# A change to a kernel

A Trainium2 kernel in raw Bass. Each change is traced through the code before it is run; then its result is given, and at the end why.

## The reference

~~~python
import numpy as np
import jax
import jax.numpy as jnp
def _softmax(x, axis=-1):
    return jax.nn.softmax(x, axis=axis)
def _gelu(x):
    return jax.nn.gelu(x, approximate=True)
def _silu(x):
    return jax.nn.silu(x)
def _sigmoid(x):
    return jax.nn.sigmoid(x)
def _layernorm(x, axis=-1, eps=1e-05):
    m = jnp.mean(x, axis=axis, keepdims=True)
    v = jnp.var(x, axis=axis, keepdims=True)
    return (x - m) / jnp.sqrt(v + eps)
def _scatter_add(tgt, idx, src, axis=0):
    return tgt.at[idx].add(src)
def _segment_sum(src, seg, n):
    return jax.ops.segment_sum(src, seg, n)
kernel_name = 'mk_adj_resnorm_d1_adj_r2_59a106'
def setup_inputs(seed: int=0):
    np.random.seed(seed)
    _w = jnp.asarray
    def _rec_inputs():
        import jax
        import jax.numpy as jnp
        _gk = jax.random.key(seed)
        x = -0.000929 + 1 * jax.random.normal(jax.random.fold_in(_gk, 1), (8192, 64), jnp.float32)
        _a = jax.random.bernoulli(jax.random.fold_in(_gk, 2), 0.000488281, (8192, 8192))
        _a = jnp.logical_or(_a, jnp.swapaxes(_a, -1, -2))
        _a = jnp.logical_or(_a, jnp.eye(8192, dtype=bool))
        _af = _a.astype(jnp.float32)
        _af = _af * jax.random.uniform(jax.random.fold_in(_gk, 3), (8192, 8192), jnp.float32, 0.05, 6.10351e-05)
        adj = _af
        return (x, adj)
    x, adj = _rec_inputs()
    def _L0_gnn_setup():
        import jax, jax.numpy as jnp
        import numpy as np
        N, D = (8192, 64)
        key = jax.random.key(seed)
        k1, k2, k3, k4 = jax.random.split(key, 4)
        X = jax.random.normal(k1, (N, D), dtype=jnp.float32)
        A_hat = jax.random.uniform(k2, (N, N), dtype=jnp.float32) / N
        w = jax.random.uniform(k3, (N,), dtype=jnp.float32)
        W_agg = jax.random.normal(k4, (D, D), dtype=jnp.float32) * (1.0 / np.sqrt(D))
        return {'X': X, 'A_hat': A_hat, 'w': w, 'W_agg': W_agg}
    _L0_gnn_all = _L0_gnn_setup()
    _L0_gnn_in = {k: v for k, v in _L0_gnn_all.items() if k in ('w', 'W_agg')}
    del _L0_gnn_all
    return {'x': x, 'adj': adj, 'L0_gnn_w': _L0_gnn_in['w'], 'L0_gnn_W_agg': _L0_gnn_in['W_agg']}
def reference(x, adj, L0_gnn_w, L0_gnn_W_agg):
    import jax
    import jax.numpy as jnp
    def _L0_gnn_ref(X, A_hat, w, W_agg):
        import jax, jax.numpy as jnp
        import numpy as np
        N, D = (8192, 64)
        agg = A_hat @ (X @ W_agg)
        aggregated_term = w[:, None] * jax.nn.relu(agg)
        residual_term = (1.0 - w)[:, None] * X
        return aggregated_term + residual_term
    x = _layernorm(x + _L0_gnn_ref(x, adj, L0_gnn_w, L0_gnn_W_agg), axis=-1)
    return x
_drawn_inputs = setup_inputs
def setup_inputs(seed=0):
    import zlib
    import numpy as np
    out = dict(_drawn_inputs(seed))
    spreads = {}
    factors = {}
    for name, (base, spread) in spreads.items():
        noise = np.random.default_rng([zlib.crc32(name.encode()), seed]).standard_normal(out[name].shape)
        drawn = base * np.exp(spread * noise) if base else spread * noise
        out[name] = jnp.asarray(drawn.astype(out[name].dtype))
    for name, factor in factors.items():
        out[name] = (out[name] * factor).astype(out[name].dtype)
    return out
~~~

## The kernel

This version passes the check below.

~~~python
import concourse.bass as bass
from concourse import mybir
from contextlib import ExitStack
P = 128
D = 64
EPS = 1e-5
HALVES = 1
MAIN_SLOTS = 4
MID_SLOTS = 3
LAST_SLOTS = 1
SUB = 64
MAIN_LOADS = (22, 22, 20)
MID_LOADS = (16, 12, 12, 8, 8, 4, 2, 2)
LAST_LOADS = (10, 12, 12, 10, 7, 5, 4, 2, 2)
def gnn_residual_layernorm(nc, x, adj_main, adj_mid, adj_last, w, w_agg, out):
    fp32 = mybir.dt.float32
    ALU = mybir.AluOpType
    ACT = mybir.ActivationFunctionType
    AX = mybir.AxisListType
    T = x.shape[0] // P
    G = adj_main.shape[0]
    MID, LAST = G, G + 1
    MID_T0 = G * MAIN_SLOTS
    LAST_T0 = MID_T0 + MID_SLOTS
    COLS, MID_COLS = MAIN_SLOTS * P, MID_SLOTS * P
    C = len(MAIN_LOADS)
    SLOT = max(MAIN_LOADS) * COLS
    LAST_AT = T * MID_COLS
    assert SUB == T == sum(MAIN_LOADS) == sum(MID_LOADS) == sum(LAST_LOADS) and LAST_T0 + LAST_SLOTS == T
    assert LAST_AT + T * P <= C * SLOT and LAST_AT > (C - 1) * SLOT
    DVE_PRE = 2
    DVE_GROUP, VAR_STEP = 7, 6
    LAST_STEP0 = DVE_PRE + LAST * DVE_GROUP
    LAST_VAR_STEP = 4
    ctx = ExitStack()
    with ctx:
        def sb(name, shape):
            return ctx.enter_context(nc.sbuf_tensor(name, shape, fp32))
        def psum(name, shape):
            return ctx.enter_context(nc.psum_tensor(name, shape, fp32))
        def sem(name):
            return ctx.enter_context(nc.semaphore(name))
        ring = sb("ring", [P, C * SLOT])
        x_sb = sb("x_sb", [P, T, D])
        res = sb("res", [P, T, D])
        w_sb = sb("w_sb", [P, T])
        two_minus_w = sb("two_minus_w", [P, T])
        wagg2 = sb("wagg2", [P, D])
        eps = sb("eps", [P, 1])
        aggT = sb("aggT", [P, COLS])
        y = sb("y", [P, MAIN_SLOTS, D])
        sq = sb("sq", [P, MAIN_SLOTS, D])
        rowsum = sb("rowsum", [P, MAIN_SLOTS])
        varsum = sb("varsum", [P, MAIN_SLOTS])
        std = sb("std", [P, MAIN_SLOTS])
        rstd = sb("rstd", [P, MAIN_SLOTS])
        y_last = sb("y_last", [P, D])
        rstd_last = sb("rstd_last", [P, 1])
        std_last = sb("std_last", [P, 1])
        stats = sb("stats", [P, 6])
        mv = sb("mv", [P, 2])
        bank = psum("bank", [P, 8, 512])
        acc = bank[:, 0]
        mid_acc = bank[:, 1, 0:MID_COLS]
        last_acc = bank[:, 2, 0:P]
        rows_ps = bank[:, 3, 0:MAIN_SLOTS * D]
        mid_rows = bank[:, 4, 0:MID_SLOTS * D]
        last_rows = bank[:, 5, 0:D]
        loaded = [sem(f"loaded{c}") for c in range(C)]
        mid_loaded = [sem(f"mid_loaded{k}") for k in range(len(MID_LOADS))]
        last_loaded = [sem(f"last_loaded{k}") for k in range(len(LAST_LOADS))]
        slot_free = sem("slot_free")
        x_in, w_in, wagg_in = sem("x_in"), sem("w_in"), sem("wagg_in")
        eps_ready = sem("eps_ready")
        mid_done, last_done = sem("mid_done"), sem("last_done")
        agg_copied = sem("agg_copied")
        rows_done = sem("rows_done")
        dve_step = sem("dve_step")
        std_ready = sem("std_ready")
        out_ready = sem("out_ready")
        stored = sem("stored")
        out_rows = out.rearrange("(p t) d -> p t d", p=P)
        block = ctx.enter_context(nc.Block())
        @block.sync
        def _(sp):
            sp.dma_start(x_sb[:], x.rearrange("(p t) d -> p t d", p=P)).then_inc(x_in, 16)
            sp.dma_start(w_sb[:], w.rearrange("(p t) -> p t", p=P)).then_inc(w_in, 16)
            def main_load(c, load):
                j, n = sum(MAIN_LOADS[:c]), MAIN_LOADS[c]
                sp.dma_start(ring[:, c * SLOT:c * SLOT + n * COLS], load[:, :, j:j + n].rearrange("o q s n -> (o q) (s n)")
                             ).then_inc(loaded[c], 16)
            for c in range(C):
                main_load(c, adj_main[0:1, 0])
            with sp.Fori(1, G) as g:
                for c in range(C):
                    sp.wait_ge(slot_free, g * C + (c + 1 - C))
                    main_load(c, adj_main[bass.ds(g, 1), 0])
            j, freed = 0, 0
            for k, n in enumerate(MID_LOADS):
                while freed * SLOT < (j + n) * MID_COLS:
                    freed += 1
                    sp.wait_ge(slot_free, (G - 1) * C + freed)
                sp.dma_start(ring[:, j * MID_COLS:(j + n) * MID_COLS],
                             adj_mid[0, :, j:j + n].rearrange("q s n -> q (s n)")).then_inc(mid_loaded[k], 16)
                j += n
            sp.wait_ge(slot_free, G * C)
            j = 0
            for k, n in enumerate(LAST_LOADS):
                sp.dma_start(ring[:, LAST_AT + j * P:LAST_AT + (j + n) * P],
                             adj_last[:, j:j + n].rearrange("q s n -> q (s n)")).then_inc(last_loaded[k], 16)
                j += n
            sp.wait_ge(out_ready, LAST)
            sp.dma_start(out_rows[:, 0:LAST_T0], res[:, 0:LAST_T0]).then_inc(stored, 16)
        @block.gpsimd
        def _(pool):
            nc.gpsimd.memset(eps[:], EPS).then_inc(eps_ready, 1)
        @block.tensor
        def _(pe):
            pe.wait_ge(x_in, 16)
            pe.wait_ge(wagg_in, 32)
            def contract(into, at, cols, j0, n):
                for s in range(n):
                    j = j0 + s
                    last = nc.tensor.matmul(into[j % 2 * D:(j % 2 + 1) * D, 0:cols], x_sb[:, j],
                                            ring[:, at + s * cols:at + (s + 1) * cols], start=j < 2, stop=j >= T - 2)
                return last
            def turn_back(rows, n, copied):
                pe.wait_ge(agg_copied, copied)
                for i in range(n):
                    last = nc.tensor.matmul(rows[:, i * D:(i + 1) * D], aggT[:, i * P:(i + 1) * P], wagg2[:], start=True, stop=True)
                last.then_inc(rows_done, 1)
            with pe.Fori(0, G) as g:
                for c in range(C):
                    pe.wait_ge(loaded[c], g * 16 + 16)
                    contract(acc, c * SLOT, COLS, sum(MAIN_LOADS[:c]), MAIN_LOADS[c]).then_inc(slot_free, 1)
                pe.wait_ge(dve_step, g * DVE_GROUP + DVE_PRE)
                turn_back(rows_ps, MAIN_SLOTS, g + 1)
            j = 0
            for k, n in enumerate(MID_LOADS):
                pe.wait_ge(mid_loaded[k], 16)
                last = contract(mid_acc, j * MID_COLS, MID_COLS, j, n)
                j += n
            last.then_inc(mid_done, 1)
            turn_back(mid_rows, MID_SLOTS, MID + 1)
            j = 0
            for k, n in enumerate(LAST_LOADS):
                pe.wait_ge(last_loaded[k], 16)
                last = contract(last_acc, LAST_AT + j * P, P, j, n)
                j += n
            last.then_inc(last_done, 1)
            turn_back(last_rows, LAST_SLOTS, LAST + 1)
        @block.scalar
        def _(act):
            for h in range(2):
                act.dma_start(wagg2[h * D:(h + 1) * D, :], w_agg).then_inc(wagg_in, 16)
            nc.scalar.preload_act_table_set("sqrt_and_others")
            act.wait_ge(eps_ready, 1)
            def std_of(out_std, var, scale, var_step):
                act.wait_ge(dve_step, var_step)
                nc.scalar.activation(out_std, var, ACT.Sqrt, bias=eps[:, 0:1], scale=scale).then_inc(std_ready, 1)
            with act.Fori(0, G) as g:
                act.wait_ge(slot_free, g * C + C)
                nc.scalar.copy(aggT[:], acc).then_inc(agg_copied, 1)
                std_of(std[:], varsum[:], 1.0 / D, g * DVE_GROUP + (DVE_PRE + VAR_STEP))
                act.wait_ge(out_ready, g + 1)
            act.wait_ge(mid_done, 1)
            nc.scalar.copy(aggT[:, 0:MID_COLS], mid_acc).then_inc(agg_copied, 1)
            std_of(std[:, 0:MID_SLOTS], varsum[:, 0:MID_SLOTS], 1.0 / D, MID * DVE_GROUP + (DVE_PRE + VAR_STEP))
            act.wait_ge(last_done, 1)
            nc.scalar.copy(aggT[:, 0:P], last_acc).then_inc(agg_copied, 1)
            std_of(std_last[:], mv[:, 1:2], 1.0, LAST_STEP0 + LAST_VAR_STEP)
            act.wait_ge(out_ready, LAST + 1)
            act.dma_start(out_rows[:, LAST_T0:T], res[:, LAST_T0:T]).then_inc(stored, 16)
            act.wait_ge(stored, 2 * 16)
        @block.vector
        def _(dve):
            def step(instruction, count):
                instruction.then_inc(dve_step, 1)
                dve.wait_ge(dve_step, count)
            def over_row(v):
                return v.rearrange("p (n o) -> p n o", o=1).to_broadcast([P, v.shape[1], D])
            dve.wait_ge(w_in, 16)
            step(nc.vector.tensor_scalar(two_minus_w[:], w_sb[:], -1.0, 2.0, ALU.mult, ALU.add), 1)
            dve.wait_ge(x_in, 16)
            step(nc.vector.tensor_tensor(res[:], x_sb[:], over_row(two_minus_w[:]), ALU.mult), DVE_PRE)
            def normalise(g, t0, n, base):
                v, s, residual = y[:, 0:n], sq[:, 0:n], res[:, bass.ds(t0, n)]
                step(nc.vector.tensor_tensor(v, v, residual, ALU.add), base + 2)
                step(nc.vector.tensor_reduce(rowsum[:, 0:n], v, AX.X, ALU.add), base + 3)
                step(nc.vector.scalar_tensor_tensor(out=v, in0=over_row(rowsum[:, 0:n]), scalar=-1.0 / D, in1=v,
                                                    op0=ALU.mult, op1=ALU.add), base + 4)
                step(nc.vector.tensor_tensor(s, v, v, ALU.mult), base + 5)
                step(nc.vector.tensor_reduce(varsum[:, 0:n], s, AX.X, ALU.add), base + VAR_STEP)
                dve.wait_ge(std_ready, g + 1)
                step(nc.vector.reciprocal(rstd[:, 0:n], std[:, 0:n]), base + DVE_GROUP)
                nc.vector.tensor_tensor(residual, v, over_row(rstd[:, 0:n]), ALU.mult).then_inc(out_ready, 1)
            def weigh(rows, t0, n, base):
                step(nc.vector.scalar_tensor_tensor(out=y[:, 0:n], in0=rows.rearrange("p (n d) -> p n d", d=D), scalar=0.0,
                                                    in1=over_row(w_sb[:, bass.ds(t0, n)]), op0=ALU.max, op1=ALU.mult), base + 1)
            with dve.Fori(0, G) as g:
                base = g * DVE_GROUP + DVE_PRE
                dve.wait_ge(rows_done, g + 1)
                weigh(rows_ps, g * MAIN_SLOTS, MAIN_SLOTS, base)
                normalise(g, g * MAIN_SLOTS, MAIN_SLOTS, base)
            base = MID * DVE_GROUP + DVE_PRE
            dve.wait_ge(rows_done, MID + 1)
            weigh(mid_rows, MID_T0, MID_SLOTS, base)
            normalise(MID, MID_T0, MID_SLOTS, base)
            v, t = y_last[:], LAST_T0
            dve.wait_ge(rows_done, LAST + 1)
            step(nc.vector.tensor_scalar(v, last_rows, 0.0, w_sb[:, t:t + 1], ALU.max, ALU.mult), LAST_STEP0 + 1)
            step(nc.vector.tensor_tensor(v, v, res[:, t], ALU.add), LAST_STEP0 + 2)
            step(nc.vector.bn_stats(stats[:], v), LAST_STEP0 + 3)
            step(nc.vector.bn_aggr(mv[:], stats[:]), LAST_STEP0 + LAST_VAR_STEP)
            dve.wait_ge(std_ready, LAST + 1)
            step(nc.vector.reciprocal(rstd_last[:], std_last[:]), LAST_STEP0 + 5)
            nc.vector.tensor_scalar(res[:, t], v, mv[:, 0:1], rstd_last[:, 0:1], ALU.subtract, ALU.mult).then_inc(out_ready, 1)
def kernel(x, adj, L0_gnn_w, L0_gnn_W_agg):
    import numpy as np
    import concourse.bacc as bacc
    from concourse.bass_utils import run_bass_kernel_spmd
    n = x.shape[0]
    t = n // P
    c = t // SUB
    g = (t - MID_SLOTS - LAST_SLOTS) // MAIN_SLOTS
    mid_t0 = g * MAIN_SLOTS
    last_t0 = mid_t0 + MID_SLOTS
    a = np.asarray(adj).reshape(P, t, P, t)
    main = a[:, :mid_t0].reshape(P, g, MAIN_SLOTS // HALVES, HALVES, P, c, SUB).transpose(1, 5, 4, 6, 3, 2, 0)
    mid = a[:, mid_t0:last_t0].reshape(P, MID_SLOTS // HALVES, HALVES, P, c, SUB).transpose(4, 3, 5, 2, 1, 0)
    last = a[:, last_t0:].reshape(P, LAST_SLOTS // HALVES, HALVES, P, t).transpose(3, 4, 2, 1, 0)
    arrays = {
        "x_dram": np.ascontiguousarray(x),
        "adj_main_dram": np.ascontiguousarray(main).reshape(g, c, P, SUB, MAIN_SLOTS * P),
        "adj_mid_dram": np.ascontiguousarray(mid).reshape(c, P, SUB, MID_SLOTS * P),
        "adj_last_dram": np.ascontiguousarray(last).reshape(P, t, LAST_SLOTS * P),
        "w_dram": np.ascontiguousarray(L0_gnn_w),
        "w_agg_dram": np.ascontiguousarray(L0_gnn_W_agg),
    }
    nc = bacc.Bacc("TRN2", target_bir_lowering=False, num_devices=1)
    args = [nc.dram_tensor(name, v.shape, mybir.dt.from_np(v.dtype), kind="ExternalInput").ap() for name, v in arrays.items()]
    out = nc.dram_tensor("out_dram", x.shape, mybir.dt.float32, kind="ExternalOutput").ap()
    gnn_residual_layernorm(nc, *args, out)
    r = run_bass_kernel_spmd(nc, [arrays], core_ids=[0])
    return r.results[0]["out_dram"]
~~~

## The check

Each version is built for the chip and then run in the instruction-level simulator with its race detector on. The run must end, and the outputs must be finite and agree with the reference within bounds. A version can fail by a data race, a semaphore race, a deadlock, NaN or inf, wrong values, a read of memory that it has not written, or a refusal by the build. The simulator fills memory that was never written with NaN and refuses most reads of bytes that still belong to an earlier tile.

## Change 1, to the kernel above

~~~diff
--- before.py
+++ after.py
@@ -6,32 +6,28 @@
 EPS = 1e-5
 HALVES = 1
 MAIN_SLOTS = 4
-MID_SLOTS = 3
-LAST_SLOTS = 1
+MID_SLOTS = 4
+LAST_SLOTS = 4
 SUB = 64
-MAIN_LOADS = (22, 22, 20)
-MID_LOADS = (16, 12, 12, 8, 8, 4, 2, 2)
-LAST_LOADS = (10, 12, 12, 10, 7, 5, 4, 2, 2)
+LOADS = (22, 22, 20)
+LAST_PIECES = (8, 4, 4, 2, 1, 1)
 def gnn_residual_layernorm(nc, x, adj_main, adj_mid, adj_last, w, w_agg, out):
     fp32 = mybir.dt.float32
     ALU = mybir.AluOpType
     ACT = mybir.ActivationFunctionType
     AX = mybir.AxisListType
     T = x.shape[0] // P
-    G = adj_main.shape[0]
-    MID, LAST = G, G + 1
-    MID_T0 = G * MAIN_SLOTS
-    LAST_T0 = MID_T0 + MID_SLOTS
-    COLS, MID_COLS = MAIN_SLOTS * P, MID_SLOTS * P
-    C = len(MAIN_LOADS)
-    SLOT = max(MAIN_LOADS) * COLS
-    LAST_AT = T * MID_COLS
-    assert SUB == T == sum(MAIN_LOADS) == sum(MID_LOADS) == sum(LAST_LOADS) and LAST_T0 + LAST_SLOTS == T
-    assert LAST_AT + T * P <= C * SLOT and LAST_AT > (C - 1) * SLOT
+    MAIN = adj_main.shape[0]
+    G = MAIN + 2
+    LAST_T0 = T - LAST_SLOTS
+    COLS = MAIN_SLOTS * P
+    C = len(LOADS)
+    SLOT = max(LOADS) * COLS
+    ACT_TILES = 2
+    assert SUB == T == sum(LOADS) and sum(LAST_PIECES) == LOADS[-1] and G * MAIN_SLOTS == T == 64
+    assert MID_SLOTS == LAST_SLOTS == MAIN_SLOTS
     DVE_PRE = 2
     DVE_GROUP, VAR_STEP = 7, 6
-    LAST_STEP0 = DVE_PRE + LAST * DVE_GROUP
-    LAST_VAR_STEP = 4
     ctx = ExitStack()
     with ctx:
         def sb(name, shape):
@@ -46,7 +42,7 @@
         w_sb = sb("w_sb", [P, T])
         two_minus_w = sb("two_minus_w", [P, T])
         wagg2 = sb("wagg2", [P, D])
-        eps = sb("eps", [P, 1])
+        eps, ones = sb("eps", [P, 1]), sb("ones", [P, len(LAST_PIECES) - 1])
         aggT = sb("aggT", [P, COLS])
         y = sb("y", [P, MAIN_SLOTS, D])
         sq = sb("sq", [P, MAIN_SLOTS, D])
@@ -54,26 +50,15 @@
         varsum = sb("varsum", [P, MAIN_SLOTS])
         std = sb("std", [P, MAIN_SLOTS])
         rstd = sb("rstd", [P, MAIN_SLOTS])
-        y_last = sb("y_last", [P, D])
-        rstd_last = sb("rstd_last", [P, 1])
-        std_last = sb("std_last", [P, 1])
-        stats = sb("stats", [P, 6])
-        mv = sb("mv", [P, 2])
         bank = psum("bank", [P, 8, 512])
         acc = bank[:, 0]
-        mid_acc = bank[:, 1, 0:MID_COLS]
-        last_acc = bank[:, 2, 0:P]
-        rows_ps = bank[:, 3, 0:MAIN_SLOTS * D]
-        mid_rows = bank[:, 4, 0:MID_SLOTS * D]
-        last_rows = bank[:, 5, 0:D]
+        rows_ps = bank[:, 1, 0:MAIN_SLOTS * D]
         loaded = [sem(f"loaded{c}") for c in range(C)]
-        mid_loaded = [sem(f"mid_loaded{k}") for k in range(len(MID_LOADS))]
-        last_loaded = [sem(f"last_loaded{k}") for k in range(len(LAST_LOADS))]
+        piece_loaded = [sem(f"piece_loaded{k}") for k in range(1, len(LAST_PIECES))]
         slot_free = sem("slot_free")
         x_in, w_in, wagg_in = sem("x_in"), sem("w_in"), sem("wagg_in")
         eps_ready = sem("eps_ready")
-        mid_done, last_done = sem("mid_done"), sem("last_done")
-        agg_copied = sem("agg_copied")
+        act_copied, dve_copied = sem("act_copied"), sem("dve_copied")
         rows_done = sem("rows_done")
         dve_step = sem("dve_step")
         std_ready = sem("std_ready")
@@ -85,91 +70,79 @@
         def _(sp):
             sp.dma_start(x_sb[:], x.rearrange("(p t) d -> p t d", p=P)).then_inc(x_in, 16)
             sp.dma_start(w_sb[:], w.rearrange("(p t) -> p t", p=P)).then_inc(w_in, 16)
-            def main_load(c, load):
-                j, n = sum(MAIN_LOADS[:c]), MAIN_LOADS[c]
-                sp.dma_start(ring[:, c * SLOT:c * SLOT + n * COLS], load[:, :, j:j + n].rearrange("o q s n -> (o q) (s n)")
+            def load(c, group):
+                j, n = sum(LOADS[:c]), LOADS[c]
+                sp.dma_start(ring[:, c * SLOT:c * SLOT + n * COLS], group[:, :, j:j + n].rearrange("o q s n -> (o q) (s n)")
                              ).then_inc(loaded[c], 16)
             for c in range(C):
-                main_load(c, adj_main[0:1, 0])
-            with sp.Fori(1, G) as g:
+                load(c, adj_main[0:1, 0])
+            with sp.Fori(1, MAIN) as g:
                 for c in range(C):
                     sp.wait_ge(slot_free, g * C + (c + 1 - C))
-                    main_load(c, adj_main[bass.ds(g, 1), 0])
-            j, freed = 0, 0
-            for k, n in enumerate(MID_LOADS):
-                while freed * SLOT < (j + n) * MID_COLS:
-                    freed += 1
-                    sp.wait_ge(slot_free, (G - 1) * C + freed)
-                sp.dma_start(ring[:, j * MID_COLS:(j + n) * MID_COLS],
-                             adj_mid[0, :, j:j + n].rearrange("q s n -> q (s n)")).then_inc(mid_loaded[k], 16)
-                j += n
-            sp.wait_ge(slot_free, G * C)
-            j = 0
-            for k, n in enumerate(LAST_LOADS):
-                sp.dma_start(ring[:, LAST_AT + j * P:LAST_AT + (j + n) * P],
-                             adj_last[:, j:j + n].rearrange("q s n -> q (s n)")).then_inc(last_loaded[k], 16)
-                j += n
-            sp.wait_ge(out_ready, LAST)
+                    load(c, adj_main[bass.ds(g, 1), 0])
+            for c in range(C):
+                sp.wait_ge(slot_free, MAIN * C + (c + 1 - C))
+                load(c, adj_mid[0:1])
+            last = adj_last.rearrange("(o q) s n -> o q s n", o=1)
+            for c in range(C - 1):
+                sp.wait_ge(slot_free, (MAIN + 1) * C + (c + 1 - C))
+                load(c, last)
+            sp.wait_ge(slot_free, (MAIN + 1) * C)
+            j, at = sum(LOADS[:-1]), (C - 1) * SLOT
+            for k, n in enumerate(LAST_PIECES):
+                sp.dma_start(ring[:, at:at + n * COLS], adj_last[:, j:j + n].rearrange("q s n -> q (s n)")
+                             ).then_inc(piece_loaded[k - 1] if k else loaded[C - 1], 16)
+                j, at = j + n, at + n * COLS
+            sp.wait_ge(out_ready, G - 1)
             sp.dma_start(out_rows[:, 0:LAST_T0], res[:, 0:LAST_T0]).then_inc(stored, 16)
         @block.gpsimd
         def _(pool):
             nc.gpsimd.memset(eps[:], EPS).then_inc(eps_ready, 1)
+            for k, piece in enumerate(piece_loaded):
+                nc.gpsimd.memset(ones[:, k:k + 1], 1.0).then_inc(piece, 1)
         @block.tensor
         def _(pe):
-            pe.wait_ge(x_in, 16)
-            pe.wait_ge(wagg_in, 32)
-            def contract(into, at, cols, j0, n):
+            def contract(at, j0, n):
                 for s in range(n):
                     j = j0 + s
-                    last = nc.tensor.matmul(into[j % 2 * D:(j % 2 + 1) * D, 0:cols], x_sb[:, j],
-                                            ring[:, at + s * cols:at + (s + 1) * cols], start=j < 2, stop=j >= T - 2)
+                    last = nc.tensor.matmul(acc[j % 2 * D:(j % 2 + 1) * D], x_sb[:, j],
+                                            ring[:, at + s * COLS:at + (s + 1) * COLS], start=j < 2, stop=j >= T - 2)
                 return last
-            def turn_back(rows, n, copied):
-                pe.wait_ge(agg_copied, copied)
-                for i in range(n):
-                    last = nc.tensor.matmul(rows[:, i * D:(i + 1) * D], aggT[:, i * P:(i + 1) * P], wagg2[:], start=True, stop=True)
+            with pe.Fori(0, G) as g:
+                pe.wait_ge(x_in, 16)
+                pe.wait_ge(wagg_in, 32)
+                for c in range(C - 1):
+                    pe.wait_ge(loaded[c], g * 16 + 16)
+                    contract(c * SLOT, sum(LOADS[:c]), LOADS[c]).then_inc(slot_free, 1)
+                pe.wait_ge(loaded[C - 1], g * 16 + 16)
+                j, at = sum(LOADS[:-1]), (C - 1) * SLOT
+                for k, n in enumerate(LAST_PIECES):
+                    if k:
+                        pe.wait_ge(piece_loaded[k - 1], (g + 1) // G * 16 + 1)
+                    last = contract(at, j, n)
+                    j, at = j + n, at + n * COLS
+                last.then_inc(slot_free, 1)
+                pe.wait_ge(dve_step, g * DVE_GROUP + DVE_PRE)
+                for i in range(MAIN_SLOTS):
+                    if i < ACT_TILES:
+                        pe.wait_ge(act_copied, g * ACT_TILES + (i + 1))
+                    else:
+                        pe.wait_ge(dve_copied, g * (MAIN_SLOTS - ACT_TILES) + (i + 1 - ACT_TILES))
+                    last = nc.tensor.matmul(rows_ps[:, i * D:(i + 1) * D], aggT[:, i * P:(i + 1) * P], wagg2[:], start=True, stop=True)
                 last.then_inc(rows_done, 1)
-            with pe.Fori(0, G) as g:
-                for c in range(C):
-                    pe.wait_ge(loaded[c], g * 16 + 16)
-                    contract(acc, c * SLOT, COLS, sum(MAIN_LOADS[:c]), MAIN_LOADS[c]).then_inc(slot_free, 1)
-                pe.wait_ge(dve_step, g * DVE_GROUP + DVE_PRE)
-                turn_back(rows_ps, MAIN_SLOTS, g + 1)
-            j = 0
-            for k, n in enumerate(MID_LOADS):
-                pe.wait_ge(mid_loaded[k], 16)
-                last = contract(mid_acc, j * MID_COLS, MID_COLS, j, n)
-                j += n
-            last.then_inc(mid_done, 1)
-            turn_back(mid_rows, MID_SLOTS, MID + 1)
-            j = 0
-            for k, n in enumerate(LAST_LOADS):
-                pe.wait_ge(last_loaded[k], 16)
-                last = contract(last_acc, LAST_AT + j * P, P, j, n)
-                j += n
-            last.then_inc(last_done, 1)
-            turn_back(last_rows, LAST_SLOTS, LAST + 1)
         @block.scalar
         def _(act):
             for h in range(2):
                 act.dma_start(wagg2[h * D:(h + 1) * D, :], w_agg).then_inc(wagg_in, 16)
             nc.scalar.preload_act_table_set("sqrt_and_others")
             act.wait_ge(eps_ready, 1)
-            def std_of(out_std, var, scale, var_step):
-                act.wait_ge(dve_step, var_step)
-                nc.scalar.activation(out_std, var, ACT.Sqrt, bias=eps[:, 0:1], scale=scale).then_inc(std_ready, 1)
             with act.Fori(0, G) as g:
                 act.wait_ge(slot_free, g * C + C)
-                nc.scalar.copy(aggT[:], acc).then_inc(agg_copied, 1)
-                std_of(std[:], varsum[:], 1.0 / D, g * DVE_GROUP + (DVE_PRE + VAR_STEP))
+                for i in range(ACT_TILES):
+                    nc.scalar.copy(aggT[:, i * P:(i + 1) * P], acc[:, i * P:(i + 1) * P]).then_inc(act_copied, 1)
+                act.wait_ge(dve_step, g * DVE_GROUP + (DVE_PRE + VAR_STEP))
+                nc.scalar.activation(std[:], varsum[:], ACT.Sqrt, bias=eps[:, 0:1], scale=1.0 / D).then_inc(std_ready, 1)
                 act.wait_ge(out_ready, g + 1)
-            act.wait_ge(mid_done, 1)
-            nc.scalar.copy(aggT[:, 0:MID_COLS], mid_acc).then_inc(agg_copied, 1)
-            std_of(std[:, 0:MID_SLOTS], varsum[:, 0:MID_SLOTS], 1.0 / D, MID * DVE_GROUP + (DVE_PRE + VAR_STEP))
-            act.wait_ge(last_done, 1)
-            nc.scalar.copy(aggT[:, 0:P], last_acc).then_inc(agg_copied, 1)
-            std_of(std_last[:], mv[:, 1:2], 1.0, LAST_STEP0 + LAST_VAR_STEP)
-            act.wait_ge(out_ready, LAST + 1)
             act.dma_start(out_rows[:, LAST_T0:T], res[:, LAST_T0:T]).then_inc(stored, 16)
             act.wait_ge(stored, 2 * 16)
         @block.vector
@@ -183,38 +156,25 @@
             step(nc.vector.tensor_scalar(two_minus_w[:], w_sb[:], -1.0, 2.0, ALU.mult, ALU.add), 1)
             dve.wait_ge(x_in, 16)
             step(nc.vector.tensor_tensor(res[:], x_sb[:], over_row(two_minus_w[:]), ALU.mult), DVE_PRE)
-            def normalise(g, t0, n, base):
-                v, s, residual = y[:, 0:n], sq[:, 0:n], res[:, bass.ds(t0, n)]
-                step(nc.vector.tensor_tensor(v, v, residual, ALU.add), base + 2)
-                step(nc.vector.tensor_reduce(rowsum[:, 0:n], v, AX.X, ALU.add), base + 3)
-                step(nc.vector.scalar_tensor_tensor(out=v, in0=over_row(rowsum[:, 0:n]), scalar=-1.0 / D, in1=v,
-                                                    op0=ALU.mult, op1=ALU.add), base + 4)
-                step(nc.vector.tensor_tensor(s, v, v, ALU.mult), base + 5)
-                step(nc.vector.tensor_reduce(varsum[:, 0:n], s, AX.X, ALU.add), base + VAR_STEP)
-                dve.wait_ge(std_ready, g + 1)
-                step(nc.vector.reciprocal(rstd[:, 0:n], std[:, 0:n]), base + DVE_GROUP)
-                nc.vector.tensor_tensor(residual, v, over_row(rstd[:, 0:n]), ALU.mult).then_inc(out_ready, 1)
-            def weigh(rows, t0, n, base):
-                step(nc.vector.scalar_tensor_tensor(out=y[:, 0:n], in0=rows.rearrange("p (n d) -> p n d", d=D), scalar=0.0,
-                                                    in1=over_row(w_sb[:, bass.ds(t0, n)]), op0=ALU.max, op1=ALU.mult), base + 1)
             with dve.Fori(0, G) as g:
                 base = g * DVE_GROUP + DVE_PRE
+                residual = res[:, bass.ds(g * MAIN_SLOTS, MAIN_SLOTS)]
+                dve.wait_ge(slot_free, g * C + C)
+                for i in range(ACT_TILES, MAIN_SLOTS):
+                    nc.vector.tensor_copy(aggT[:, i * P:(i + 1) * P], acc[:, i * P:(i + 1) * P]).then_inc(dve_copied, 1)
                 dve.wait_ge(rows_done, g + 1)
-                weigh(rows_ps, g * MAIN_SLOTS, MAIN_SLOTS, base)
-                normalise(g, g * MAIN_SLOTS, MAIN_SLOTS, base)
-            base = MID * DVE_GROUP + DVE_PRE
-            dve.wait_ge(rows_done, MID + 1)
-            weigh(mid_rows, MID_T0, MID_SLOTS, base)
-            normalise(MID, MID_T0, MID_SLOTS, base)
-            v, t = y_last[:], LAST_T0
-            dve.wait_ge(rows_done, LAST + 1)
-            step(nc.vector.tensor_scalar(v, last_rows, 0.0, w_sb[:, t:t + 1], ALU.max, ALU.mult), LAST_STEP0 + 1)
-            step(nc.vector.tensor_tensor(v, v, res[:, t], ALU.add), LAST_STEP0 + 2)
-            step(nc.vector.bn_stats(stats[:], v), LAST_STEP0 + 3)
-            step(nc.vector.bn_aggr(mv[:], stats[:]), LAST_STEP0 + LAST_VAR_STEP)
-            dve.wait_ge(std_ready, LAST + 1)
-            step(nc.vector.reciprocal(rstd_last[:], std_last[:]), LAST_STEP0 + 5)
-            nc.vector.tensor_scalar(res[:, t], v, mv[:, 0:1], rstd_last[:, 0:1], ALU.subtract, ALU.mult).then_inc(out_ready, 1)
+                step(nc.vector.scalar_tensor_tensor(out=y[:], in0=rows_ps.rearrange("p (n d) -> p n d", d=D), scalar=0.0,
+                                                    in1=over_row(w_sb[:, bass.ds(g * MAIN_SLOTS, MAIN_SLOTS)]),
+                                                    op0=ALU.max, op1=ALU.mult), base + 1)
+                step(nc.vector.tensor_tensor(y[:], y[:], residual, ALU.add), base + 2)
+                step(nc.vector.tensor_reduce(rowsum[:], y[:], AX.X, ALU.add), base + 3)
+                step(nc.vector.scalar_tensor_tensor(out=y[:], in0=over_row(rowsum[:]), scalar=-1.0 / D, in1=y[:],
+                                                    op0=ALU.mult, op1=ALU.add), base + 4)
+                step(nc.vector.tensor_tensor(sq[:], y[:], y[:], ALU.mult), base + 5)
+                step(nc.vector.tensor_reduce(varsum[:], sq[:], AX.X, ALU.add), base + VAR_STEP)
+                dve.wait_ge(std_ready, g + 1)
+                step(nc.vector.reciprocal(rstd[:], std[:]), base + DVE_GROUP)
+                nc.vector.tensor_tensor(residual, y[:], over_row(rstd[:]), ALU.mult).then_inc(out_ready, 1)
 def kernel(x, adj, L0_gnn_w, L0_gnn_W_agg):
     import numpy as np
     import concourse.bacc as bacc
~~~

### Trace

1. The hunks in order.
 - Constants: `MID_SLOTS = LAST_SLOTS = 4`, one `LOADS = (22, 22, 20)`, `LAST_PIECES = (8, 4, 4, 2, 1, 1)`. `MAIN = adj_main.shape[0]`, `G = MAIN + 2`, `ACT_TILES = 2`.
 - Buffers: new `ones` [128, 5]; `y_last`, `rstd_last`, `std_last`, `stats`, `mv` removed.
 - PSUM: `acc` stays bank 0, `rows_ps` moves to bank 1, the other accumulators go.
 - Semaphores: five `piece_loaded`; `act_copied` and `dve_copied` replace `agg_copied`; `mid_done`, `last_done` and the mid and last load semaphores go.
 - Sync: every group loads through three ring slots; the last group's third slot comes in six pieces.
 - GpSimd: five memsets of `ones`, each adding 1 to a `piece_loaded`.
 - TensorE: one loop of G trips; x and w_agg waits move inside; per-tile copy waits.
 - ScalarE: copies tiles 0 and 1 of `acc`. VectorE: copies tiles 2 and 3, then runs the former group body for all groups.

2. Shapes. On the host t = 64, so g = (64 - 4 - 4) // 4 = 14. MAIN = 14, G = 16, and G * 4 = 64 meets the assert. `adj_mid` is [1, 128, 64, 512] and `adj_last` is [128, 64, 512]. `adj_mid[0:1]` and `adj_last.rearrange("(o q) s n -> o q s n", o=1)` both give the four dimensions that `load` slices. 8+4+4+2+1+1 = 20 = `LOADS[-1]`. The ring is 3 * 22 * 512 * 4 = 135168 bytes per partition, unchanged; with x and res at 16 KiB each the total is far below 208 KiB.

3. Does a load overwrite a ring slot still in use? At g = 1, c = 0 the wait is 3 - 2 = 1, the first release of group 0. At g = 13, c = 2 it is 39, the release of group 12's third slot. For mid, c = 0 waits for 42 - 2 = 40 = 13*3 + 1. For last, c = 0 waits for 45 - 2 = 43 = 14*3 + 1, and the pieces wait for 45. Each `slot_free` increment sits on the last matmul of its slot, and the Trainium skill page on TensorE says matmuls complete in program order. The waits cover reuse.

4. Can PE read a slot before it lands? `loaded[c]` needs g*16 + 16; trip 0 needs 16, trip 7 needs 128, trip 15 needs 256. Sixteen loads exist per slot, piece 0 counting as the last for `loaded[2]` through `piece_loaded[k - 1] if k else loaded[C - 1]`. A later load on the same semaphore is issued only after PE released the slot, so partial increments cannot mix.

5. The semaphores with two kinds of increment need care. `(g + 1) // G * 16 + 1` is 1 for g = 0..14 and 17 for g = 15. The GpSimd memset supplies 1. Could a DMA's partial increments meet an early wait for 1? The piece DMAs are issued after `sp.wait_ge(slot_free, (MAIN + 1) * C)`, which follows PE's waits in trips 0 to 14. Trip 0's wait needs the memset, so the memset increment precedes the DMA as well. Then 17 needs 1 plus the full 16. The DMA page advises a dedicated semaphore that is 0 at first DMA use and waits in multiples of 16, which this departs from. By count, 17 still implies that all sixteen increments came. Whether the builder objects to the mixture, or to the division in a wait value, is not shown by the printed lines.

6. Removed waits. PE once waited on `agg_copied` for the whole tile; now tiles 0 and 1 need `act_copied` g*2 + 1 and g*2 + 2, tiles 2 and 3 need `dve_copied` g*2 + 1 and g*2 + 2. In trip 0 these are 1, 2, 1, 2; in trip 15 they are 31, 32, 31, 32. The producers increment twice per trip, so the values match. All four waits precede the next trip's matmuls into `acc`, so the next `start` does not overwrite a tile still being copied.

7. Is `rows_ps` overwritten early? PE waits for `dve_step` g*7 + 2. For g = 1 that is 9, the reciprocal of group 0, well after the VectorE read of `rows_ps` at step 3. `aggT` reuse: the next copies wait for `slot_free`, raised by a matmul that comes after the earlier turn-back matmuls in PE order. Both close on those waits.

8. Elementwise body. Trip 0 counts 3 to 9, trip 15 counts 108 to 114; ScalarE waits for g*7 + 8, 113 in the last trip, which is `varsum`. `std` is overwritten only after the next `varsum`, itself after the earlier reciprocal. The first store waits for `out_ready` 15 and covers tiles 0 to 59; the second follows `out_ready` 16 and covers 60 to 63.

9. Who touches bank 0 at once? `acc = bank[:, 0]` is 512 fp32, exactly one 2 KiB bank on all 128 partitions. ScalarE runs `act.wait_ge(slot_free, g * C + C)`, then `nc.scalar.copy(aggT[:, i * P:(i + 1) * P], acc[:, i * P:(i + 1) * P])` for i = 0, 1. VectorE runs `dve.wait_ge(slot_free, g * C + C)`, then `nc.vector.tensor_copy` on `acc` for i = 2, 3. At g = 0 both wake at `slot_free` = 3. Does anything put one after the other? ScalarE waits on no `dve_copied`, VectorE on no `act_copied`, and PE's waits for them in this trip come after the `slot_free` increment that releases both. The columns are disjoint, 0 to 255 against 256 to 511, and both are reads, so no bytes conflict. Yet the bank and all four quadrants are the same. The Trainium skill page on PSUM counts a ScalarE read with a VectorE read on one bank × quadrant as a collision, disjoint columns included. The former kernel had only ScalarE read `acc`.

10. The rest of PSUM. While PE writes `rows_ps` in bank 1 after tile 0's copy, ScalarE and VectorE may still read bank 0; different banks do not collide. While VectorE reads bank 1, PE works on bank 0 for the next group. No second conflict appears.

11. Weighing. Counts, shapes, slots and stores agree. The one fault found is the unordered pair of reads of bank 0 by ScalarE and VectorE, released by the same semaphore value in every trip from g = 0. A detector that looks only at byte overlap would let it through, and then the version would pass. One that keeps engines apart by bank would report it in the first group. The mixed `piece_loaded` semaphores are a smaller risk. The forecast is a PSUM bank conflict.

Verdict before the run: it fails with a data race (chance of passing: 36 in 100).

### Result

The version failed with a data race.

~~~text
PsumBankConflict: PSUM bank conflict (core 0): Activation READ(bank) and the earlier DVE READ(bank) both use PSUM bank 0, partitions 0-31, and nothing orders them: the earlier instruction is DVE instruction #4 and engine Activation is only synchronized with DVE instructions through #0.
Prior Instruction I-279 : DVE TensorCopy out=[dt.float32@aggT_set+384:[[512, 128], [1, 128]]] in=[dt.float32@bank_set+384:[[4096, 128], [1, 128]]]  update:S[dve_copied]++1
Current Instruction I-245 : ACT TensorCopy wait:S[slot_free]>=R[Activation_tmp_242] out=[dt.float32@aggT_set:[[512, 128], [1, 128]]] in=[dt.float32@bank_set:[[4096, 128], [1, 128]]]  update:S[act_copied]++1
~~~

## Trying a fix

Step 9 found this: DVE I-279, reading `acc` at +384 (tile 3), and Activation I-245, reading tile 0, share bank 0, partitions 0-31, after the same `slot_free` value. VectorE must wait for both `act_copied` increments of its trip, because TensorE consumes tiles 0 and 1 first.

~~~diff
--- before.py
+++ after.py
@@ -161,4 +161,5 @@
                 residual = res[:, bass.ds(g * MAIN_SLOTS, MAIN_SLOTS)]
                 dve.wait_ge(slot_free, g * C + C)
+                dve.wait_ge(act_copied, g * ACT_TILES + ACT_TILES)
                 for i in range(ACT_TILES, MAIN_SLOTS):
                     nc.vector.tensor_copy(aggT[:, i * P:(i + 1) * P], acc[:, i * P:(i + 1) * P]).then_inc(dve_copied, 1)
~~~

The new wait asks for 2 in trip 0 and 32 in trip 15, so both ScalarE reads end before VectorE reads bank 0. The next ScalarE reads follow TensorE's `dve_copied` waits through `slot_free`. ScalarE's copies need only `out_ready` of the previous trip, so no cycle forms, and no space is added. The remaining risk is a hidden objection to the mixed `piece_loaded` increments. Chance of passing: 84 in 100.

The patched version passed the check.

The pass confirms that ordering the two readers clears the report and that no second fault stops the run; the patched version was not run on a chip. It cures the fault and keeps the copies split, but gives up their overlap within a trip. "VectorE must wait" is too strong: ScalarE could wait on `dve_copied`, or each engine could copy its own partition quadrants, untested. "need only `out_ready`" omits ScalarE's `slot_free` wait.

## Why change 1 failed

The deciding rule is the one in the Trainium skill's PSUM page: two engines on one bank × quadrant need an order between them, reads against reads included. Before the change ScalarE alone read `acc`, and TensorE's waits kept its own writes apart from that reader.

A chip would be harmed where the two streams overlap: that page measured a ScalarE read with a VectorE read at disjoint columns raising `PSUM_COLLISION` and mostly returning wrong data to the readers. This kernel on a chip: not run.

The trace in hindsight. The forecast of a PSUM bank conflict was right, and step 9 decided it.

Recounted: the `slot_free` waits 1, 39, 40, 43 and 45, `loaded` at 256, `piece_loaded` 1 and 17, `dve_step` 9, 113 and 114, and the copy counts to 32 all agree with the code.

Step 5 left open whether the builder would object to the mixed `piece_loaded` increments or to `(g + 1) // G * 16 + 1`. The patched version keeps both and passes, so this check accepts them. Step 5's departure from the rule of a dedicated DMA semaphore that is 0 at first DMA use remains, and no run here shows what a chip does with it. Step 11's doubt, whether a detector looking only at byte overlap would let the version through, is settled by the message: it names the bank and its partitions as the conflict.

To carry over. When two engines access PSUM, as when a copy out of it is split between ScalarE and VectorE, check that the accesses lie in different banks or quadrants, or that semaphores order them; disjoint columns and read-only access do not suffice.
